# A change to a kernel

A Trainium2 kernel in raw Bass. Each change is traced through the code before it is run; then its result is given, and at the end why.

## The inputs

The reference program's inputs, by name, type and shape:

~~~text
L0_attn_x: float32 [1, 2048, 128]
L0_attn_ln_gamma: float32 [128]
L0_attn_ln_beta: float32 [128]
L0_attn_w_qkv: float32 [128, 384]
L0_attn_b_qkv: float32 [384]
L0_attn_w_out: float32 [128, 128]
L0_attn_b_out: float32 [128]
L0_ffn_ln1_g: float32 [128]
L0_ffn_ln1_b: float32 [128]
L0_ffn_ln2_g: float32 [128]
L0_ffn_ln2_b: float32 [128]
L0_ffn_Wq: float32 [128, 128]
L0_ffn_bq: float32 [128]
L0_ffn_Wk: float32 [128, 128]
L0_ffn_bk: float32 [128]
L0_ffn_Wv: float32 [128, 128]
L0_ffn_bv: float32 [128]
L0_ffn_Wo: float32 [128, 128]
L0_ffn_bo: float32 [128]
L0_ffn_Wr: float32 [128, 8]
L0_ffn_br: float32 [8]
L0_ffn_e_w1: float32 [8, 128, 512]
L0_ffn_e_b1: float32 [8, 512]
L0_ffn_e_w2: float32 [8, 512, 128]
L0_ffn_e_b2: float32 [8, 128]
L1_attn_W_in: float32 [128, 256]
L1_attn_conv_w: float32 [256, 1, 4]
L1_attn_conv_b: float32 [256]
L1_attn_W_x: float32 [256, 40]
L1_attn_W_dt: float32 [8, 256]
L1_attn_b_dt: float32 [256]
L1_attn_A_log: float32 [256, 16]
L1_attn_D: float32 [256]
L1_attn_W_out: float32 [256, 128]
L1_ffn_weight: float32 [128, 128]
L1_ffn_alpha: float32 [1]
L1_ffn_bias: float32 [128]
L2_attn_Wq: float32 [128, 128]
L2_attn_bq: float32 [128]
L2_attn_Wk: float32 [128, 128]
L2_attn_bk: float32 [128]
L2_attn_Wv: float32 [128, 128]
L2_attn_bv: float32 [128]
L2_attn_Wo: float32 [128, 128]
L2_attn_bo: float32 [128]
L2_attn_orf: float32 [32, 8]
L2_ffn_rW1: float32 [64, 128]
L2_ffn_rb1: float32 [64]
L2_ffn_ln_g: float32 [64]
L2_ffn_ln_b: float32 [64]
L2_ffn_rW2: float32 [8, 64]
L2_ffn_rb2: float32 [8]
L2_ffn_qW: float32 [8, 128, 128]
L2_ffn_qb: float32 [8, 128]
L2_ffn_kW: float32 [8, 128, 128]
L2_ffn_kb: float32 [8, 128]
L2_ffn_vW: float32 [8, 128, 128]
L2_ffn_vb: float32 [8, 128]
L2_ffn_oW: float32 [8, 128, 128]
L2_ffn_ob: float32 [8, 128]
L3_attn_conv_w: float32 [4, 1, 128]
L3_attn_conv_b: float32 [128]
L3_attn_Wp: float32 [128, 128]
L3_attn_bp: float32 [128]
L3_attn_Ws: float32 [128, 64]
L3_attn_bs: float32 [64]
L3_attn_A_log: float32 [64]
L3_attn_dt_log: float32 [64]
L3_attn_Wo: float32 [64, 128]
L3_attn_bo: float32 [128]
L3_ffn_W_router: float32 [128, 4]
L3_ffn_W1: float32 [4, 128, 512]
L3_ffn_b1: float32 [4, 512]
L3_ffn_Wo: float32 [512, 128]
L3_ffn_bo: float32 [128]
L3_ffn_ln_gamma: float32 [128]
L3_ffn_ln_beta: float32 [128]
~~~

## The kernel

This version passes the check below. Parts that the changes do not touch are left out, as marked.

~~~python
import concourse.bass as bass
from concourse import mybir
from contextlib import ExitStack
import numpy as np
F32 = mybir.dt.float32
BF16 = mybir.dt.bfloat16
ALU = mybir.AluOpType
ACT = mybir.ActivationFunctionType
X = mybir.AxisListType.X
P = 128
T = 2048
NT = T // P
# ... lines 13 to 46 left out
        self.ps = ctx.enter_context(nc.psum_tensor("psum", [P, 8, 512], F32))
# ... lines 48 to 89 left out
def transpose_tokens(c, pe, src, bank0, done, src_ready=None):
# ... lines 91 to 105 left out
def evacuate(c, act, src_bank, dst, done, first, out_ready, bias=0.0, scale=1.0):
# ... lines 107 to 127 left out
class Attention:
    def __init__(self, c, ctx):
# ... lines 130 to 142 left out
        self.oTs = sb(ctx, "out_channels", [P, 512], F32)
# ... lines 144 to 155 left out
        self.c, self.at, self.buffers = c, at, buffers
        self.filled, self.ones_set = c.sem("attn_filled"), c.sem("attn_ones_set")
    def gpsimd(self):
        g, at = self.c.nc.gpsimd, self.at
# ... lines 160 to 166 left out
        at = self.at
# ... lines 168 to 193 left out
class Span:
# ... lines 195 to 204 left out
    def step_base(self, tile):
        return sum(4 * self.steps(i) for i in range(tile)) if self.causal else tile * (2 * NT)
    def max_base(self, tile):
        return sum(NPAIR * self.chunks(i) for i in range(tile)) if self.causal else tile * (NPAIR * NC)
class Ring:
    BANK0, BANKS = 4, 3
    def __init__(self, span, lead, tiles, routed):
        self.span, self.lead, self.late = span, lead, 2 if span.causal else 1
        self.tiles, self.routed = tiles, routed
        self.orders = [self.fills(i) for i in range(tiles + 1)]
# ... lines 215 to 222 left out
    def due(self, i, s):
        steps = self.span.steps(i)
        g, u = s // steps, s % steps
        names = []
        if u == min(2, steps - 1):
            group, ahead = self.rows_in(g)
            if self.routed or i + ahead < self.tiles:
                names.append(f"rows{group}")
        if i > 0 and s == min(4, 4 * steps - 2):
            names.append("out")
        if self.routed and s == 12:
            names.append("q")
        if self.routed and i > 0 and s in (14, 20):
            names.append("outT" if s == 14 else "proj")
        return names
    def fills(self, i):
        if i == self.tiles:
            return [(0, 0), (0, 1), "out", "outT", "proj"] if self.routed else ["out"]
        steps = 4 * self.span.steps(i)
        order = [(0, 0), (0, 1)]
        for s in range(steps):
            if s + 1 < steps:
                order += [(s + 1, 0), (s + 1, 1)]
            order += self.due(i, s)
        return order
    def place(self, i, name):
        return self.orders[i].index(name)
    def number(self, i, n):
        return self.base[i] + n if isinstance(i, int) else i * self.size + n
    def bank(self, i, n):
        return self.BANK0 + (self.base[i] + n if isinstance(i, int) else n) % self.BANKS
    def free_when(self, i, n):
        return self.number(i, n + 1)
    def read_when(self, i, n):
        return self.number(i, n + 1 + self.BANKS)
def share(n, u, steps):
    return range(u * n // steps, (u + 1) * n // steps)
def attention_loop(c, at, lead, tri=None, routed=None, keys_placed=None):
    nc = c.nc
    G = 4
    tiles = routed.tiles if routed else NT
    span = Span(tri is not None)
    ring = Ring(span, lead, tiles, routed is not None)
    SLOTS = 3
    oT = c.ps[:, 7, :]
    def first_pass_of(i, g):
        ahead, group = divmod(g + lead, G)
        return group, i + ahead
    def exists(tile):
        return routed is not None or tile < tiles
    def each_tile(eng, body):
        if not routed:
            for i in range(tiles):
                body(i)
            return tiles
        for i in range(2 * routed.least_rounds):
            body(i)
        rounds = eng.value_load(routed.rounds[0:1, 0:1], min_val=routed.least_rounds, max_val=tiles // 2)
        for r in range(routed.least_rounds, tiles // 2):
            with eng.If(rounds > r):
                body(2 * r)
                body(2 * r + 1)
        return rounds * 2
    def kx(tile):
        return at.kx[:, tile % 2 if routed else 0]
    def vx(tile):
        return at.v[:, tile % 2 if routed else 0]
    q_loaded = [c.sem(f"attn_q_loaded{k}") for k in range(2)]
    max_loaded = [c.sem(f"attn_max_loaded{g}") for g in range(G)]
    s1_ready, s1_read = c.sem("attn_s1_ready"), c.sem("attn_s1_read")
    s2_ready, s2_read, pv_done = c.sem("attn_s2_ready"), c.sem("attn_s2_read"), c.sem("attn_pv_done")
    negm_ready, mparts_ready = c.sem("attn_negm_ready"), c.sem("attn_mparts_ready")
    first_rows_turned, first_rows_copied = c.sem("attn_first_rows_turned"), c.sem("attn_first_rows_copied")
    oT_copied, oT_filled = c.sem("attn_oT_copied"), c.sem("attn_oT_filled")
    pool_chain, rden_ready, heads_ready = c.sem("attn_pool_chain"), c.sem("attn_rden_ready"), c.sem("attn_heads_ready")
    if routed:
        k_loaded = [[c.sem(f"attn_k_loaded{k}{g}") for g in range(G)] for k in range(2)]
        v_loaded = [c.sem(f"attn_v_loaded{k}") for k in range(2)]
        last_y_stored = c.sem("attn_last_y_stored")
        first_q_turned, first_q_copied = c.sem("attn_first_q_turned"), c.sem("attn_first_q_copied")
        qparts_ready, w_out_loaded, y_stored = c.sem("attn_qparts_ready"), c.sem("attn_w_out_loaded"), c.sem("attn_y_stored")
    QL = 16 * (2 * NR if routed else 2)
    KL = 16 * 2 * 2
    ML = 16 * 2
    VL = KL
    with nc.Block() as block:
        @block.sync
        def _(sp):
            def load_q(tile):
                slot, loaded = tile % SLOTS, q_loaded[tile % 2]
                if routed:
                    sp.wait_ge(qparts_ready, tile + 1)
                    for j in range(2):
                        for r, which in enumerate(PARTS_Q):
                            sp.dma_start(at.q[64 * j + r:64 * j + ROWS:NR, slot, :, :],
                                         routed.qparts[64 * j:64 * j + 64, which, :]).then_inc(loaded, 16)
                else:
                    for j in range(2):
                        sp.dma_start(at.q[64 * j:64 * j + ROWS, slot, :, :],
                                     at.q_dram[j].rearrange("p d r t -> (d r) p t")[:, :, tile * P:(tile + 1) * P]).then_inc(loaded, 16)
            def load_max(g, tile):
                for j in range(2):
                    sp.dma_start(at.q[64 * j + ROWS:64 * j + ROWS + 3, tile % SLOTS, 2 * g:2 * g + 2, :],
                                 at.mrow[6 * j:6 * j + 6, g, :]).then_inc(max_loaded[g], 16)
            def load_later_max(i, g):
                group, ahead = ring.rows_in(g)
                if exists(i + ahead):
                    sp.wait_ge(s2_read, ring.read_when(i, ring.place(i, f"rows{group}")))
                    load_max(group, i + ahead)
            def expert(tile):
                return sp.value_load(routed.expert_of[0:1, tile:tile + 1], min_val=0, max_val=routed.E - 1)
            def load_pair(tile, g, pp, e):
                load_keys(at, sp, tile % 2, e, 2 * g + pp, k_loaded[tile % 2][g])
            def load_group(tile, g, e):
                for pp in range(2):
                    load_pair(tile, g, pp, e)
            def load_values(tile, quarter, e):
                sp.dma_start(at.v[:, tile % 2, 4 * quarter:4 * quarter + 4],
                             routed.v_dram[bass.ds(e, 1), :, 4 * quarter:4 * quarter + 4].rearrange("e p t h d -> (e p) t h d")).then_inc(v_loaded[tile % 2], 16)
            def after_step(i, s):
                sp.wait_ge(s2_read, ring.read_when(i, ring.place(i, (s, 1))))
            def load_w_out(e):
                sp.dma_start(routed.w_out_now[:, :], routed.w_out_dram[bass.ds(e, 1)].rearrange("e p d -> (e p) d")).then_inc(w_out_loaded, 16)
            def tile_loads(i):
                for g in range(G):
                    load_later_max(i, g)
                    if g == 0 and i + 2 < tiles:
                        load_q(i + 2)
            def routed_loads(i):
                this, following, e = expert(i), expert(i + 1), expert(i + 2)
                for g in range(G):
                    load_later_max(i, g)
                    keys_of = (i + 1, 3, following) if g == 0 else (i + 2, g - 1, e)
                    load_pair(keys_of[0], keys_of[1], 0, keys_of[2])
                    after_step(i, 8 * g + 5)
                    if g == 0:
                        sp.wait_ge(pv_done, span.step_base(i) + 4)
                    load_values(i + 1, g, following)
                    if g == 3:
                        load_q(i + 2)
                    after_step(i, 8 * g + 7)
                    load_pair(keys_of[0], keys_of[1], 1, keys_of[2])
                    if g == 3 and i > 0:
                        sp.wait_ge(s2_read, ring.read_when(i, ring.place(i, "proj")))
                        sp.dma_start(routed.y_dram[i], routed.y[:, :]).then_inc(y_stored, 16)
                        load_w_out(this)
            if routed:
                first, second = expert(0), expert(1)
                load_group(0, 0, first)
            load_q(0)
            if routed:
                for g in range(1, G):
                    load_group(0, g, first)
                load_w_out(first)
                for quarter in range(4):
                    load_values(0, quarter, first)
                for g in range(G - 1):
                    load_group(1, g, second)
            load_q(1)
            for g in range(lead - ring.late):
                sp.wait_ge(first_rows_copied, g + 1)
                load_max(g, 0)
            done = each_tile(sp, routed_loads if routed else tile_loads)
            if routed:
                pieces_ahead, pieces_placed = (done + 2) * (KL // 2), done * (KL // 2)
                sp.wait_ge(y_stored, done * 16)
                for g in range(G):
                    sp.wait_ge(max_loaded[g], done * ML + (ML if g < 2 else 0))
                for k in range(2):
                    sp.wait_ge(v_loaded[k], pieces_placed if k else pieces_ahead)
                    for g in range(G):
# ... lines 394 to 399 left out
            else:
                for k in range(2):
                    sp.wait_ge(q_loaded[k], tiles // 2 * QL)
                for g in range(G):
                    sp.wait_ge(max_loaded[g], tiles * ML)
        @block.gpsimd
        def _(pool):
# ... lines 407 to 423 left out
            def split_max(g, tile):
                pool.wait_ge(negm_ready, tile * G + (g + 1))
# ... lines 426 to 437 left out
            def whole_tile(i):
                if routed:
                    routed.load_index(pool, i + 2, i % 2)
                for g in range(G):
# ... lines 442 to 446 left out
                        pool.wait_ge(q_loaded[(i + 1) % 2], ((i + 1) // 2 + 1) * QL)
                        pool.wait_ge(s2_read, ring.read_when(i, ring.place(i, "q")))
                        split_q()
                    if exists(tile):
                        split_max(group, tile)
            done = each_tile(pool, whole_tile)
            if routed:
                for k in range(2):
                    pool.wait_ge(routed.gathered[k], done * 8 + 16)
        @block.tensor
        def _(pe):
            def first_pass(g, unit, tile, halves=(0, 1)):
                chunks = span.chunks(tile)
                pp, chunk = unit // chunks, unit % chunks
                if unit == 0 and 1 in halves:
                    if g == 0:
                        pe.wait_ge(q_loaded[tile % 2], (tile // 2 + 1) * QL)
                    if routed:
                        pe.wait_ge(k_loaded[tile % 2][g], (tile // 2 + 1) * KL)
                    elif tile == 0:
                        pe.wait_ge(keys_placed[g], 16 * 2 * 2)
                pair = 2 * g + pp
                n = g * 2 * chunks + unit
                width = span.width(tile, chunk)
                diagonal = tri is not None and chunk == chunks - 1
                if 1 in halves:
                    pe.wait_ge(s1_read, span.max_base(tile) + (n + 1))
                for j in halves:
                    last = nc.tensor.matmul(c.ps[:, 2 * (n % 2) + j, 0:width], at.q[64 * j:64 * j + ROWS, tile % SLOTS, pair, :],
                                            kx(tile)[64 * j:64 * j + ROWS, pair, chunk * 512:chunk * 512 + width],
                                            start=True, stop=not diagonal)
                if diagonal:
                    for j in halves:
                        last = nc.tensor.matmul(c.ps[:, 2 * (n % 2) + j, width - P:width], c.identb[:, :], tri.query[:, :], start=False, stop=True)
                if 0 in halves:
                    last.then_inc(s1_ready, 1)
            def second_pass(s, halves, i):
                steps = span.steps(i)
                g, u = s // steps, s % steps
                if u == 0 and 0 in halves:
                    pe.wait_ge(max_loaded[g], i * ML + ML)
                kts = span.key_tiles(i, u)
                diagonal = tri is not None and i in kts
                place = [ring.place(i, (s, j)) for j in range(2)]
                for j in halves:
                    pe.wait_ge(s2_read, ring.free_when(i, place[j]))
                for kk, kt in enumerate(kts):
                    for pp in range(2):
                        pair = 2 * g + pp
                        opening, closing = kk == 0 and pp == 0, kt == kts[-1] and pp == 1
                        for j in halves:
                            last = nc.tensor.matmul(c.ps[:, ring.bank(i, place[j]), (2 * kk + pp) * P:(2 * kk + pp + 1) * P],
                                                    kx(i)[64 * j:64 * j + ROWS + 3, pair, kt * P:(kt + 1) * P],
                                                    at.q[64 * j:64 * j + ROWS + 3, i % SLOTS, pair, :],
                                                    start=opening or not diagonal, stop=not diagonal)
                            if closing and not diagonal:
                                last.then_inc(s2_ready, 1)
                if diagonal:
                    kk = len(kts) - 1
                    for j in halves:
                        nc.tensor.matmul(c.ps[:, ring.bank(i, place[j]), 2 * kk * P:(2 * kk + 2) * P], c.identb[:, :],
                                         tri.key[:, :].unsqueeze(1).to_broadcast([P, 2, P]), start=False, stop=True).then_inc(s2_ready, 1)
            def weighted_values(s, i):
                steps = span.steps(i)
                g, u = s // steps, s % steps
                kts = span.key_tiles(i, u)
                for kk, kt in enumerate(kts):
                    for pp in range(2):
                        for j in range(2):
                            m = 2 * pp + j
                            last = nc.tensor.matmul(oT[32 * m:32 * m + HD + 1, g * P:(g + 1) * P], vx(i)[:, kt, 4 * g + m, :],
                                                    at.prob[:, s % 4, j, kk, pp * P:(pp + 1) * P], start=kt == 0, stop=u == steps - 1 and kt == kts[-1])
                last.then_inc(pv_done, 1)
            def turn_rows(g, bank):
                return nc.tensor.transpose(c.ps[:, bank, :].bitcast(BF16)[0:12, 0:P],
                                           at.mparts[:, g, :, :, :].rearrange("p j n a -> p (j n a)"), c.identb[:, :])
            def turn_out(i, n):
                pe.wait_ge(s2_read, ring.free_when(i, n))
                pe.wait_ge(oT_copied, i + 1)
                for g in range(G):
                    last = nc.tensor.transpose(c.ps[:, ring.bank(i, n), g * P:(g + 1) * P], at.oTs[:, g * P:(g + 1) * P], c.ident[:, :])
                last.then_inc(s2_ready, 1)
            def turn_heads(i, n):
                pe.wait_ge(s2_read, ring.free_when(i, n))
                pe.wait_ge(heads_ready, i + 1)
                nc.tensor.transpose(c.ps[:, ring.bank(i, n), 0:P], c.heads[:, 0, :], c.ident[:, :]).then_inc(s2_ready, 1)
            def project(i, n, turned):
                pe.wait_ge(s2_read, ring.free_when(i, n))
                pe.wait_ge(s2_read, ring.read_when(i, turned))
                pe.wait_ge(w_out_loaded, i * 16)
                nc.tensor.matmul(c.ps[:, ring.bank(i, n), 0:P], routed.outT[:, :], routed.w_out_now[:, :], start=True, stop=True).then_inc(s2_ready, 1)
            def side_work(i, g, name):
                n = ring.place(i, name)
                if name == "out":
                    turn_out(i, n)
                elif name == "outT":
                    turn_heads(i, n)
                elif name == "proj":
                    project(i, n, ring.place(i, "outT"))
                elif name == "q":
                    pe.wait_ge(s2_read, ring.free_when(i, n))
                    pe.wait_ge(routed.gathered[i % 2], (i // 2 + 2) * 16)
                    nc.tensor.transpose(c.ps[:, ring.bank(i, n), 0:P], routed.q[:, i % 2, :], c.ident[:, :]).then_inc(s2_ready, 1)
                else:
                    group, ahead = ring.rows_in(g)
                    pe.wait_ge(s2_read, ring.free_when(i, n))
                    pe.wait_ge(mparts_ready, (i + ahead) * G + (group + 1))
                    turn_rows(group, ring.bank(i, n)).then_inc(s2_ready, 1)
            def causal_tile(i):
                steps = span.steps(i)
                last_step = G * steps - 1
                for s in range(G * steps):
                    g, u = s // steps, s % steps
                    group, tile = first_pass_of(i, g)
                    if exists(tile):
                        for unit in share(2 * span.chunks(tile), u, steps):
                            first_pass(group, unit, tile)
                    if s < last_step:
                        second_pass(s + 1, (0, 1), i)
                    for name in ring.due(i, s):
                        side_work(i, g, name)
                    if s == last_step and exists(i + 1):
                        second_pass(0, (0, 1), i + 1)
                    if s == 0 and i > 0:
                        before = G * span.steps(i - 1) - 1
                        pe.wait_ge(s2_read, ring.read_when(i - 1, ring.place(i - 1, (before, 1))))
                        weighted_values(before, i - 1)
                    if s == 2:
                        pe.wait_ge(oT_copied, i + 1)
                        pe.wait_ge(s2_read, ring.read_when(i, ring.place(i, (0, 1))))
                        weighted_values(0, i)
                    if s >= 2:
                        pe.wait_ge(s2_read, ring.read_when(i, ring.place(i, (s - 1, 1))))
                        weighted_values(s - 1, i)
            def values_of(s, i):
                pe.wait_ge(s2_read, ring.read_when(i, ring.place(i, (s, 1))))
                weighted_values(s, i)
            def full_tile(i):
# ... lines 585 to 599 stand in the diff
                        if s + 1 < 2 * NT:
                            second_pass(s + 1, (j,), i)
                    for name in ring.due(i, s):
                        side_work(i, g, name)
                    if s + 1 == 2 * NT and exists(i + 1):
                        second_pass(0, (0, 1), i + 1)
            pe.wait_ge(oT_filled, 1)
            if routed:
                for k in range(2):
                    pe.wait_ge(routed.gathered[k], 16)
                    nc.tensor.transpose(c.ps[:, ring.BANK0 + k, 0:P], routed.q[:, k, :], c.ident[:, :]).then_inc(first_q_turned, 1)
            for g in range(lead):
                for unit in range(2 * span.chunks(0)):
                    first_pass(g, unit, 0)
                if g > 0 and g - 1 < lead - ring.late:
                    if routed and g > 1:
                        pe.wait_ge(first_q_copied, 2)
                    pe.wait_ge(mparts_ready, g)
                    turn_rows(g - 1, ring.BANK0 + 3 - g).then_inc(first_rows_turned, 1)
            pe.wait_ge(first_rows_copied, lead - ring.late)
            second_pass(0, (0, 1), 0)
            done = each_tile(pe, causal_tile if tri else full_tile)
            before = G * span.steps(tiles - 1) - 1
            closed = ring.place(tiles - 1, (before, 1))
            if routed:
# ... lines 625 to 630 stand in the diff
                turn_heads(done, 3)
                project(done, 4, 3)
        @block.scalar
        def _(act):
            def probabilities(s, j, i, n):
                kts = len(span.key_tiles(i, s % span.steps(0 if routed else i)))
                act.wait_ge(s2_ready, ring.number(i, n + 1))
                if j == 0:
                    act.wait_ge(pv_done, span.step_base(i) + (s + 1))
                nc.scalar.activation(at.prob[:, s % 4, j, 0:kts, :].rearrange("p k q -> p (k q)"),
                                     c.ps[:, ring.bank(i, n), 0:kts * 2 * P], ACT.Exp, scale=SCALE).then_inc(s2_read, 1)
            def copy_out_channels(i):
                act.wait_ge(pv_done, span.step_base(i) + 4)
                nc.scalar.activation(at.oTs[:, :], oT, ACT.Copy).then_inc(oT_copied, 1)
            def empty(name, i, n):
                bank = c.ps[:, ring.bank(i, n), :]
                act.wait_ge(s2_ready, ring.number(i, n + 1))
                if name == "out":
                    act.wait_ge(heads_ready, i)
                    nc.scalar.activation(at.out[:, :, :], bank.rearrange("p (h n) -> p h n", n=32)[:, :, 0:HD + 1], ACT.Copy).then_inc(s2_read, 1)
                elif name == "outT":
                    nc.scalar.activation(routed.outT[:, :], bank[:, 0:P], ACT.Copy).then_inc(s2_read, 1)
                elif name == "proj":
                    act.wait_ge(y_stored, i * 16)
                    nc.scalar.activation(routed.y[:, :], bank[:, 0:P], ACT.Copy).then_inc(s2_read, 1)
                elif name == "q":
                    act.wait_ge(qparts_ready, i + 2)
                    nc.scalar.activation(routed.qT[:, :], bank[:, 0:P], ACT.Copy).then_inc(s2_read, 1)
                else:
                    nc.scalar.activation(at.mrow[:, int(name[4]), :], bank.bitcast(BF16)[0:12, 0:P], ACT.Copy).then_inc(s2_read, 1)
            def whole_tile(i):
                for n, name in enumerate(ring.orders[i]):
                    if isinstance(name, str):
# ... lines 664 to 670 stand in the diff
                    act.wait_ge(first_q_turned, k + 1)
                    if k:
                        act.wait_ge(qparts_ready, k)
                    nc.scalar.activation(routed.qT[:, :], c.ps[:, ring.BANK0 + k, 0:P], ACT.Copy).then_inc(first_q_copied, 1)
            for g in range(lead - ring.late):
                act.wait_ge(first_rows_turned, g + 1)
                nc.scalar.activation(at.mrow[:, g, :], c.ps[:, ring.BANK0 + 2 - g, :].bitcast(BF16)[0:12, 0:P], ACT.Copy).then_inc(first_rows_copied, 1)
            done = each_tile(act, whole_tile)
            if routed:
                for j in range(2):
                    probabilities(0, j, done, j)
            copy_out_channels(done)
            empty("out", done, ring.place(tiles, "out"))
            if routed:
                empty("outT", done, 3)
                empty("proj", done, 4)
        @block.vector
        def _(dve):
            v = nc.vector
            def maximum(g, unit, tile):
                chunks = span.chunks(tile)
                pp, chunk = unit // chunks, unit % chunks
                n = g * 2 * chunks + unit
                dve.wait_ge(s1_ready, span.max_base(tile) + (n + 1))
                v.tensor_reduce(at.mx[:, 4 * g + 2 * pp:4 * g + 2 * pp + 2, chunk],
                                c.ps[:, 2 * (n % 2):2 * (n % 2) + 2, 0:span.width(tile, chunk)], X, ALU.max).then_inc(s1_read, 1)
            def finish_max(g, tile):
                chunks = span.chunks(tile)
                dve.wait_ge(s1_read, span.max_base(tile) + ((g + 1) * 2 * chunks + 2))
                v.tensor_reduce(at.negm[:, 4 * g:4 * g + 4], at.mx[:, 4 * g:4 * g + 4, 0:chunks], X, ALU.max, negate=True).then_inc(negm_ready, 1)
            def divided(i, n):
                dve.wait_ge(s2_read, ring.read_when(i, n))
                v.reciprocal(at.rden[:, :], at.out[:, :, HD]).then_inc(rden_ready, 1)
                dve.wait_ge(rden_ready, i)
                dst = c.heads[:, 0:1, :] if routed else c.heads[:, i:i + 1, :]
                v.tensor_tensor(dst.rearrange("p a (h d) -> p (a h) d", d=HD), at.out[:, :, 0:HD],
                                at.rden[:, :].unsqueeze(2).to_broadcast([P, H, HD]), ALU.mult).then_inc(heads_ready, 1)
            def whole_tile(i):
                for g in range(G):
                    group, tile = first_pass_of(i, g)
                    units = range(2 * span.chunks(tile)) if exists(tile) else []
                    for unit in units[:4]:
                        maximum(group, unit, tile)
                    if tri is None and g == 1 and i > 0:
                        divided(i, ring.place(i, "out"))
                    for unit in units[4:]:
                        maximum(group, unit, tile)
                    if exists(tile):
                        finish_max(group, tile)
                if tri is not None and i > 0:
                    divided(i, ring.place(i, "out"))
            v.memset(oT, 1.0).then_inc(oT_filled, 1)
            v.memset(at.start[:, 0:1], 0.0).then_inc(s1_read, 2)
            v.memset(at.start[:, 1:2], 0.0).then_inc(s2_read, ring.BANKS + ring.base[0])
            v.memset(at.start[:, 2:3], 0.0).then_inc(pv_done, 4)
            v.memset(at.start[:, 3:4], 0.0).then_inc(heads_ready, 1)
            v.memset(at.start[:, 4:5], 0.0).then_inc(oT_copied, 1)
            if routed:
                v.memset(at.start[:, 5:6], 0.0).then_inc(y_stored, 16)
                v.memset(at.start[:, 6:7], 0.0).then_inc(s2_ready, ring.base[0])
            for g in range(lead):
                for unit in range(2 * span.chunks(0)):
                    maximum(g, unit, 0)
                finish_max(g, 0)
            done = each_tile(dve, whole_tile)
            divided(done, ring.place(tiles, "out"))
            if not routed:
                dve.wait_ge(heads_ready, tiles + 1)
def l0_attention(c, at, ins, fixed):
    nc = c.nc
    c.layer = "l0a_"
    with ExitStack() as ctx:
        w = c.sb(ctx, "w_qkv", [P, 3 * P], F32)
        w_out = c.sb(ctx, "w_out", [P, P], F32)
        gamma, beta = c.sb(ctx, "gamma", [P, 1], F32), c.sb(ctx, "beta", [P, 1], F32)
        bq, bk = c.sb(ctx, "b_q", [P, 1], F32), c.sb(ctx, "b_k", [P, 1], F32)
        bv, b_out = c.sb(ctx, "b_v", [P, P], F32), c.sb(ctx, "b_out", [P, P], F32)
        b_qkv = ins["L0_attn_b_qkv"]
        pairs = [(w[:, :], ins["L0_attn_w_qkv"]), (w_out[:, :], ins["L0_attn_w_out"]),
                 (gamma[:, :], column(ins["L0_attn_ln_gamma"])), (beta[:, :], column(ins["L0_attn_ln_beta"])),
                 (bv[:, :], row_view(b_qkv[2 * P:3 * P], P)), (b_out[:, :], row_view(ins["L0_attn_b_out"], P))]
        for j in range(2):
            pairs.append((bq[64 * j:64 * j + 64, :], pair_column(b_qkv[0:P])[j]))
            pairs.append((bk[64 * j:64 * j + 64, :], pair_column(b_qkv[P:2 * P])[j]))
        keys_placed = attention_layer(c, at, pairs, [(1e-5, None, None), (1e-5, gamma, beta)],
                                      w[:, 0:P], w[:, P:2 * P], w[:, 2 * P:3 * P], bq, bk, bv, fixed)
        attention_loop(c, at, 3, keys_placed=keys_placed)
        attention_out(c, w_out, b_out, c.n, then_into_x=True)
def attention_layer(c, at, loads, norms, wq, wk, wv, bq, bk, bv, fixed):
    nc = c.nc
    w_loaded, var_ready, std_ready, chain = c.sem("w_loaded"), c.sem("var_ready"), c.sem("std_ready"), c.sem("chain")
    w_ordered = c.sem("w_ordered")
    n_ready, h_ready, hT_psum, hT_ready = c.sem("n_ready"), c.sem("h_ready"), c.sem("hT_psum"), c.sem("hT_ready")
    q_psum, k_psum, v_psum = c.sem("q_psum"), c.sem("k_psum"), c.sem("v_psum")
    v_ready = c.sem("v_ready")
    hi_ready, rest_ready, mid_ready, lo_ready = ([c.sem(f"{n}_ready{m}") for m in "kq"] for n in ("hi", "rest", "mid", "lo"))
    k_stored, q_stored, keys_placed = c.sem("k_stored"), c.sem("q_stored"), [c.sem(f"keys_placed{g}") for g in range(NPAIR // 2)]
    ps = c.ps
    def free(v):
        return v.rearrange("p t d -> p (t d)").bitcast(BF16)
    parts = ((at.hi[:, :], at.mid[:, :], at.lo[:, :]),
             (free(c.a[:, 0:NT // 2, :]), free(c.a[:, NT // 2:, :]), at.q[:, 0:2, :, :].rearrange("p k a q -> p (k a q)")))
    rest = (c.kT, c.qT)
    banks = (4, 0)
    with nc.Block() as block:
        @block.sync
        def _(sp):
            for dst, src in loads:
                sp.dma_start(dst, src, allow_slow_non_contiguous=True).then_inc(w_loaded, 16)
            if fixed:
                fixed.sync(sp)
            part_ready = ([(hi_ready[m], NC) for m in range(2)], [(mid_ready[m], 1) for m in range(2)], [(lo_ready[m], 1) for m in range(2)])
            for which in range(3):
                sp.wait_ge(*part_ready[which][0])
                store_rows(sp, at.k_rows_dram, parts[0][which], ROWS_OF_K[which], k_stored)
                sp.wait_ge(*part_ready[which][1])
                store_rows(sp, at.q_dram, parts[1][which], ROWS_OF_Q[which], q_stored)
            sp.wait_ge(q_stored, 16 * 2 * 3)
            if fixed:
                fixed.sync_end(sp)
        if fixed:
            @block.gpsimd
            def _(pool):
                fixed.gpsimd()
                fixed.wait(pool)
        @block.vector
        def _(dve):
            v = nc.vector
            link = Chain(dve, chain)
            layer_norm_vector(c, dve, link, c.x, c.n, var_ready, std_ready, 1, norms[0][0], n_ready)
            dve.wait_ge(n_ready, NC)
            layer_norm_vector(c, dve, link, c.n, c.a, var_ready, std_ready, 2, norms[1][0], h_ready)
            dve.wait_ge(w_loaded, 16 * len(loads))
            v.tensor_copy(split_pairs(at.wp[:, 1, :]), pair_order(wk)).then_inc(w_ordered, 1)
            v.tensor_copy(split_pairs(at.wp[:, 0, :]), pair_order(wq)).then_inc(w_ordered, 1)
# ... lines 806 to 832 left out
        def _(act):
# ... lines 834 to 840 left out
            for m in range(2):
                act.wait_ge(rest_ready[m], NC)
                nc.scalar.activation(parts[m][1], rest[m], ACT.Copy).then_inc(mid_ready[m], 1)
# ... lines 844 to 887 left out
def l0_ffn(c, at, ins):
# ... lines 889 to 891 left out
    with ExitStack() as ctx:
        w_out, b_out = c.sb(ctx, "w_out", [P, P], F32), c.sb(ctx, "b_out", [P, P], F32)
        with ExitStack() as actx:
# ... lines 895 to 905 left out
            attention_loop(c, at, 4, tri=DiagonalMask(c, actx), keys_placed=keys_placed)
# ... lines 907 to 923 left out
def l0_router(c, ctx, ins, E, mix, bias):
    nc = c.nc
    ps = c.ps
    with ExitStack() as rctx:
# ... lines 928 to 941 left out
        with nc.Block() as block:
# ... lines 943 to 970 left out
            def _(act):
# ... lines 972 to 975 left out
                nc.scalar.activation(bias[:, :], ps[:, 4, 0:E * 4], ACT.Copy).then_inc(b1_ready, 1)
                act.wait_ge(shifted, 1)
                nc.scalar.activation(ex[:, :, :], ex[:, :, :], ACT.Exp).then_inc(exp_ready, 1)
                for k in range(NC):
                    act.wait_ge(mixT_psum, k + 1)
                    nc.scalar.activation(mixT[:, k * 512:(k + 1) * 512], ps[0:E, k, :], ACT.Copy).then_inc(mixT_ready, 1)
# ... lines 982 to 1008 left out
def experts(c, ctx, E, w1_dram, w2_of, bias, mix):
# ... lines 1010 to 1013 left out
    with ExitStack() as ectx:
# ... lines 1015 to 1021 left out
        with nc.Block() as block:
# ... lines 1023 to 1060 left out
            def _(act):
                nc.scalar.activation(start[:, 0:1], bias[:, 0:1], ACT.Copy).then_inc(gelu_done, 4)
# ... lines 1063 to 1089 left out
    done = c.sem("residual_done")
# ... lines 1091 to 1113 left out
def l1_mamba(c, ins):
# ... lines 1115 to 1119 left out
    with ExitStack() as ctx:
# ... lines 1121 to 1126 left out
        with ExitStack() as pctx:
# ... lines 1128 to 1143 left out
            with nc.Block() as block:
# ... lines 1145 to 1174 left out
                def _(act):
# ... lines 1176 to 1182 left out
                    for k in range(NC):
                        act.wait_ge(ssm_psum, k + 1)
                        nc.scalar.activation(ssm[:, k * 512:(k + 1) * 512], ps[0:R + 2 * DS, 4 + k, :], ACT.Copy).then_inc(ssm_ready, 1)
                    act.wait_ge(w_loaded, 16 * len(loads))
                    link(nc.scalar.activation(a[:, :, :], a[:, :, :], ACT.Exp))
                    link(nc.scalar.activation(a[:, :, :], a[:, :, :], ACT.Copy, scale=-1.0))
# ... lines 1189 to 1224 left out
        with nc.Block() as block:
            @block.scalar
            def _(act):
                for k in range(2, NC):
                    for h in range(2):
                        nc.scalar.activation(y[:, h, k * 512:(k + 1) * 512], ps[:, 2 * h + k - 2, :], ACT.Copy).then_inc(y_ready, 1)
# ... lines 1231 to 1262 left out
def mamba_scan(c, ctx, rows, DS, a, dvec, delta, dx, xv):
    nc = c.nc
    ps = c.ps
    TH, S, AHEAD = rows.HALF, 2 * DS, len(rows.buffers)
    U = 4
    with ExitStack() as sctx:
# ... lines 1269 to 1278 left out
        with nc.Block() as block:
# ... lines 1280 to 1287 left out
            def _(act):
                for step in range(2 * S):
# ... lines 1290 to 1293 left out
                    if 2 <= step < S + 2:
                        nc.scalar.activation(carry[:, step - 2:step - 1], u[:, (step - 2) % U, TH - 1:TH], ACT.Copy).then_inc(carried, 1)
                    if step == S + 2:
                        act.wait_ge(added, S)
                        for g in range(2):
                            nc.scalar.activation(dx[:, g, 0:TH], ps[:, 2 * g:2 * g + 2, :].rearrange("p b n -> p (b n)"), ACT.Copy).then_inc(y_copied, 1)
# ... lines 1300 to 1341 left out
def l1_ternary(c, ins):
# ... lines 1343 to 1345 left out
    with ExitStack() as ctx:
# ... lines 1347 to 1354 left out
        with nc.Block() as block:
# ... lines 1356 to 1386 left out
            def _(act):
                act.wait_ge(wT_psum, 1)
                nc.scalar.activation(wT[:, :], ps[:, 6, 0:P], ACT.Copy).then_inc(wT_ready, 1)
                norm.scalar(act, c.nT)
def l2_performer(c, ins):
    nc = c.nc
    c.layer = "l2a_"
    M, G, EPS = 32, 4, 1e-6
    W = 4 * (HD + 1)
    ps = c.ps
    with ExitStack() as ctx:
        b_out, woT = c.sb(ctx, "b_out", [P, P], F32), c.sb(ctx, "woT", [P, P], F32)
        with ExitStack() as fctx:
# ... lines 1400 to 1406 left out
            phik, phiq = c.sb(fctx, "phi_k", [P, 4, H * M], F32), c.sb(fctx, "phi_q", [P, G, T], F32)
            kv, ksum = c.sb(fctx, "kv", [P, G, 4, HD], F32), c.sb(fctx, "k_sums", [P, G, 4, HD], F32)
# ... lines 1409 to 1418 left out
            with nc.Block() as block:
# ... lines 1420 to 1424 left out
                def _(pool):
                    nc.gpsimd.memset(own[:, :, :], 1.0).then_inc(drawn, 1)
                    nc.gpsimd.memset(own4[:, :, :], 1.0).then_inc(drawn, 1)
                    for m, n, step, width in ((own, H, HD, M), (own4, 4, M, HD)):
                        pool.wait_ge(drawn, 2 if m is own else 4)
                        nc.gpsimd.affine_select(out=m[:, :, :], in_=m[:, :, :], compare_op=ALU.is_ge, fill=0.0, base=0,
                                                pattern=[[-step, n], [0, width]], channel_multiplier=1).then_inc(drawn, 1)
                        pool.wait_ge(drawn, 3 if m is own else 5)
# ... lines 1433 to 1438 left out
                def _(pe):
# ... lines 1440 to 1463 left out
                    for t in range(NT):
# ... lines 1465 to 1467 left out
                        for g in range(G):
# ... lines 1469 to 1471 left out
                    def queries(k):
                        for g in range(G):
                            n = k * G + g
# ... lines 1475 to 1479 left out
                    def attend(k):
                        pe.wait_ge(pq_ready, (k + 1) * G)
# ... lines 1482 to 1484 left out
                        for bank, of in ((4 + k, kv), (2 + k % 2, ksum)):
                            for g in range(G):
# ... lines 1487 to 1509 left out
                def _(act):
# ... lines 1511 to 1519 left out
                    for n in range(G * NC):
                        act.wait_ge(pq_psum, n + 1)
                        nc.scalar.activation(phiq[:, n % G, (n // G) * 512:(n // G + 1) * 512], ps[:, n % 2, :], ACT.Exp).then_inc(pq_exp, 1)
                @block.vector
                def _(dve):
# ... lines 1525 to 1553 left out
                    every = own4[:, :, :].unsqueeze(1).to_broadcast([P, G, 4, HD])
                    v.tensor_tensor(kv[:, :, :, :], four[:, :, :, 0:HD], every, ALU.mult).then_inc(kv_ready, 1)
                    v.tensor_tensor(ksum[:, :, :, :], four[:, :, :, HD:HD + 1].to_broadcast([P, G, 4, HD]), every, ALU.mult).then_inc(kv_ready, 1)
# ... lines 1557 to 1568 left out
                    for k in range(NC):
                        for g in range(G):
                            n = k * G + g
# ... lines 1572 to 1581 left out
class Routed:
    def __init__(self, c, ctx, E, K):
        nc, sb = c.nc, c.sb
        self.E = E
        self.tiles = (K * T + E * (P - 1)) // P + 1
        self.listed = self.tiles + 2
# ... lines 1588 to 1603 left out
        self.y_dram = nc.dram_tensor("expert_y_dram", [self.tiles + 1, P, P], F32, kind="Internal").ap()
# ... lines 1605 to 1620 left out
        attention_loop(c, at, 3, routed=rt)
        l2_collect(c, rt, gate, y_row)
def l2_router(c, ins, rt, E, K, gate, slot, row, y_row, fixed):
    nc, ps = c.nc, c.ps
    W = P // 2
    with ExitStack() as ctx:
# ... lines 1627 to 1637 left out
        before, ones = c.sb(ctx, "before", [P, P], F32), c.sb(ctx, "ones", [P, P], F32)
# ... lines 1639 to 1659 left out
        with nc.Block() as block:
# ... lines 1661 to 1667 left out
            def _(pool):
# ... lines 1669 to 1672 left out
                nc.gpsimd.memset(before[:, :], 1.0).then_inc(drawn, 1)
                pool.wait_ge(drawn, DRAWN - 1)
                nc.gpsimd.affine_select(out=before[:, :], in_=before[:, :], compare_op=ALU.is_gt, fill=0.0, base=0,
# ... lines 1676 to 1679 left out
            def _(pe):
# ... lines 1681 to 1703 left out
                nc.tensor.matmul(ps[:, 7, 0:P], before[:, :], chosen, start=True, stop=True)
                nc.tensor.matmul(ps[:, 7, P:2 * P], ones[:, :], chosen, start=True, stop=True)
                nc.tensor.matmul(ps[:, 7, 2 * P:2 * P + 1], before[:, :], ones[:, 0:1], start=True, stop=True).then_inc(rank_psum, 1)
# ... lines 1707 to 1721 left out
            def _(act):
                act.wait_ge(wT_psum, 1)
                nc.scalar.activation(w1T[:, :], ps[:, 4, 0:W], ACT.Copy).then_inc(wT_ready, 1)
                nc.scalar.activation(w2T[:, :], ps[0:W, 4, W:W + E], ACT.Copy).then_inc(wT_ready, 1)
# ... lines 1726 to 1734 left out
                for k in range(NC):
                    act.wait_ge(mixT_psum, k + 1)
                    nc.scalar.activation(mixT[:, k * 512:(k + 1) * 512], ps[0:E, k, :], ACT.Copy).then_inc(mixT_ready, 1)
            @block.vector
            def _(dve):
# ... lines 1740 to 1795 left out
                for n in range(rt.least_rounds, rt.tiles // 2):
# ... lines 1797 to 1815 left out
def l2_prepare(c, at, ins, rt, slot, row):
    nc, ps = c.nc, c.ps
    E, K = rt.E, 2
    with ExitStack() as ctx:
# ... lines 1820 to 1836 left out
        with nc.Block() as block:
# ... lines 1838 to 1880 left out
            def _(pool):
# ... lines 1882 to 1884 left out
                pool.dma_start(rt.y_dram[used:].rearrange("i p d -> p i d"),
                               blank_y[:, :].unsqueeze(1).to_broadcast([P, rt.tiles + 1 - used, P])).then_inc(y_blanked, 16)
# ... lines 1887 to 1930 left out
            def _(act):
                def copy_weights(k, count):
                    act.wait_ge(wT_psum, count)
                    nc.scalar.activation(split_heads(wT[:, k, 0, :]), head_order(ps[:, 6 + k, 0:P]), ACT.Copy).then_inc(wT_ready, 1)
                    nc.scalar.activation(split_pairs(wT[:, k, 1, :]), pair_order(ps[:, 6 + k, P:2 * P]), ACT.Copy).then_inc(wT_ready, 1)
                    nc.scalar.activation(wT[:, k, 2:4, :].rearrange("p n d -> p (n d)"), ps[:, 6 + k, 2 * P:4 * P], ACT.Copy).then_inc(wT_ready, 1)
                def keys(e, k, r):
# ... lines 1938 to 1943 left out
                    nc.scalar.activation(parts[k][1][:, :], rest, ACT.Copy).then_inc(mid_ready, 1)
# ... lines 1945 to 2085 left out
def l3_ffn(c, ins, out):
# ... lines 2087 to 2092 left out
    with ExitStack() as ctx:
# ... lines 2094 to 2108 left out
        with nc.Block() as block:
# ... lines 2110 to 2143 left out
            def _(act):
                norm.scalar(act, c.nT)
                act.wait_ge(hot_psum, 1)
                nc.scalar.activation(hot[:, :], hot_bank, ACT.Copy).then_inc(hot_ready, 1)
# ... lines 2148 to 2171 left out
        with nc.Block() as block:
# ... lines 2173 to 2229 left out
            def _(dve):
# ... lines 2231 to 2238 left out
                def finish(k):
                    sl, tiles = slice(4 * k, 4 * k + 4), range(4 * k, 4 * k + 4)
# ... lines 2241 to 2243 left out
                    for t in tiles:
                        last = v.bn_stats(c.moments[:, t, :], c.n[:, t, :])
                    link(last)
                    for t in tiles:
# ... lines 2248 to 2250 left out
                    for t in tiles:
# ... lines 2252 to 2255 left out
                    for t in tiles:
# ... lines 2257 to 2318 left out
~~~

## The check

Each version is built for the chip and then run in the instruction-level simulator with its race detector on. The run must end, and the outputs must be finite and agree with the reference within bounds. A version can fail by a data race, a semaphore race, a deadlock, NaN or inf, wrong values, a read of memory that it has not written, or a refusal by the build. The simulator fills memory that was never written with NaN and refuses most reads of bytes that still belong to an earlier tile.

## Change 1, to the kernel above

~~~diff
--- before.py
+++ after.py
@@ -585,15 +585,15 @@
                 for s in range(2 * NT):
                     g = s // (NT // 2)
                     group, tile = first_pass_of(i, g)
-                    if s == 0 and i > 0:
-                        values_of(2 * NT - 1, i - 1)
-                    if s == 2:
+                    if s < 2 and i > 0:
+                        values_of(2 * NT - 2 + s, i - 1)
+                    if s == 3:
                         pe.wait_ge(oT_copied, i + 1)
                         if routed:
                             pe.wait_ge(v_loaded[i % 2], (i // 2 + 1) * VL)
                         values_of(0, i)
-                    if s >= 2:
-                        values_of(s - 1, i)
+                    if s >= 3:
+                        values_of(s - 2, i)
                     for j in range(2):
                         if exists(tile):
                             first_pass(group, s % (NT // 2), tile, (1 - j,))
@@ -625,6 +625,8 @@
                 pe.wait_ge(s2_read, ring.read_when(done, closed - ring.size))
             else:
                 pe.wait_ge(s2_read, ring.read_when(tiles - 1, closed))
+            if tri is None:
+                weighted_values(before - 1, tiles - 1)
             weighted_values(before, tiles - 1)
             turn_out(done, ring.place(tiles, "out"))
             if routed:
@@ -664,7 +666,7 @@
                         empty(name, i, n)
                     else:
                         probabilities(name[0], name[1], i, n)
-                    if name == ((1, 1) if tri else (0, 1)) and i > 0:
+                    if name == (1, 1) and i > 0:
                         copy_out_channels(i)
             if routed:
                 for k in range(2):
~~~

### Trace

1. Hunks in order.
 a. `full_tile`: tile i-1's last two weighted-value steps move to s = 0 and 1 of tile i. The `oT_copied` and `v_loaded` waits and `values_of(0, i)` move from s = 2 to s = 3. The steady distance grows from s-1 to s-2. Touches `at.prob` slots, bank 7 (`oT`), `pv_done`, `s2_read`, `at.v`.
 b. PE tail: without `tri`, one more `weighted_values(before - 1, tiles - 1)`.
 c. ACT `whole_tile`: `copy_out_channels(i)` now follows `(1, 1)` in both modes. Touches `at.oTs`, bank 7, `pv_done`, `oT_copied`.

2. Is each step executed exactly once, in order? A full tile has 2*NT = 32 steps. In tile 0, s = 0, 1, 2 issue nothing, s = 3 issues 0 and 1, s = 4 issues 2, s = 17 issues 15, and s = 31 issues 29. Tile 1 issues 30 of tile 0 at s = 0, 31 at s = 1, nothing at s = 2, then 0 and 1 at s = 3. After the last tile `before` = 4*8-1 = 31, so the tail issues 30 and 31. That is 32 `pv_done` increments per tile, matching `tile * (2 * NT)` in `step_base`. The order is still 0..31, so `start=kt == 0` and the closing `stop` fall as before within each group's columns of bank 7.

3. Can a `prob` slot be overwritten before PE reads it? Slots go by s % 4. ACT for step s, j = 0, waits `pv_done` >= base + s + 1. With the initial 4, that means s-3 steps of this tile are done, the last being s-4, which is the previous user of the slot. Step 6 writes slot 2 only after step 2 is counted. j = 1 comes later on ACT behind the same wait, and the increment sits on the last matmul of the step; the Trainium skill states that matmuls complete in program order. The two-step lag only uses more of the four slots. Closed by `act.wait_ge(pv_done, span.step_base(i) + (s + 1))`.

4. Does PE read a slot before it is filled? `values_of` waits `read_when` of `(s, 1)`, the value number + n + 1 + 3, and `s2_read` starts with 3 + base[0]. ACT adds one on each activation in ring order, so that count covers both halves of step s. In the tail the existing wait covers `(31, 1)` of the last tile, which is later in the ring than `(30, 1)`, so both tail reads are filled.

5. Does the longer lag starve ACT in steady state? At iteration s PE has issued values up to s-2 before `second_pass(s + 1)`. Without side entries, `(s+1, 0)` needs the entry three earlier, `(s-1, 1)`, read, and `(s+1, 1)` needs `(s, 0)`. ACT on `(s, 0)` needs value s-4, issued two iterations back. A side entry at s can need `(s, 1)`, or `(s+1, 0)` or `(s+1, 1)` if several are queued; ACT on `(s+1, 0)` needs value s-3, already issued at s-1. `values_of(s-2)` itself needs `(s-2, 1)` read, whose ACT wait is value s-6. No cycle closes.

6. The tile boundary with i = 1, ring indices (0,0)=0, (0,1)=1, (1,0)=2, (1,1)=3, (2,0)=4, (2,1)=5, (3,0)=6, (3,1)=7, then rows=8. ACT on (0,0) needs old value 28, issued at s = 30 of tile 0. ACT on (1,0) needs 29, issued at s = 31. PE at s = 0 issues 30, then second pass (1,0), needing the last entry of tile 0 read, then (1,1), needing index 0. At s = 1 it issues 31 before its second pass; that needs only old (31,1) read, which needs old value 27. ACT then passes (1,1) and reaches the copy, which waits `pv_done` >= 32 + 4, met by value 31. At s = 2 PE's (3,0) needs index 3, (3,1) needs index 4, and rows at index 8 needs index 5; ACT gets there after the copy, needing old value 30 for (2,0). At s = 3 PE waits `oT_copied` >= 2: one from the memset plus this copy. New (4,0) needs value 0, issued at s = 3 before it. Closed, no deadlock.

7. If the copy had stayed after `(0, 1)`, would old 31 still arrive? PE at s = 0 would need only early reads, but (2,1) would wait on (1,0). Placement after `(1, 1)` makes this moot: nothing PE issues before value 31 needs an entry behind the copy. At s = 0 the furthest need is index 0, and value 31 at s = 1 needs the previous tile only.

8. Do bank 7 accesses collide? ACT reads `oT` after all 32 values of tile i-1 are counted, and the next matmul into `oT` is value 0 at s = 3, behind `pe.wait_ge(oT_copied, i + 1)`. The blank iteration s = 2 writes only first-pass banks 0–3 and ring banks 4–6. For i = 0 the initial `oT_copied` of 1 serves, and `oT_filled` orders the memset ahead of PE.

9. Is `oTs` safe, and does "out" still fit? "out" is due at s == min(4, 30) = 4, after the s = 3 wait; its own `oT_copied` wait is already met. The next copy into `oTs` happens on ACT after it has waited `s2_ready` for "out", which signals PE's reads complete. DVE's `divided` waits on that same "out" entry, after four units of g = 1. The first passes feeding g = 1 begin at s = 8, beyond "out" at s = 4, so DVE is not held by anything the change delayed.

10. Routed values buffer. `load_values(i + 1, ...)` writes slot (i+1) % 2, which tile i-1 used; at g == 0 SP waits `pv_done` >= `step_base(i) + 4`, so it includes old 31 even though that is now issued at s = 1. That wait follows `after_step(i, 5)`, later than s = 1 on PE, so it adds no cycle. PE's `v_loaded` wait is now at s = 3, still ahead of value 0, and steps 30 and 31 of i-1 use `vx(i - 1)`, already waited for. Tile i+2's loads cannot start before tile i's values finish, so the `v_loaded` target stays unambiguous.

11. Routed tail. `done` is a register; ACT runs `probabilities(0, j, done, j)`, whose slot 0 needs value 28 of the last tile, issued at its s = 30. Slots 2 and 3 still hold steps 30 and 31. `copy_out_channels(done)` then needs all values, which the added line supplies. Without routing, the last wait of 512 + 4 counts 4 + 16*32, exactly met. `vx(tiles - 1)` takes the same parity for the added step as for the existing final one.

12. Causal mode: the tail is gated by `if tri is None`, `causal_tile` is unaltered, and `(1, 1)` was already its copy point. No new operand shape, name or allocation appears.

13. Semaphore races: `pv_done` still has the DVE start increment and then PE's. Value 0 of tile 0 waits for (0,1) read, and that ACT work itself waits on the start value, so the two sources are ordered.

14. Weighing. Counts, slot reuse, ring progress and the tail all close. The riskiest new access is the later `oT` copy against value 0 of the next tile, closed by the `oT_copied` wait at s == 3 together with the `pv_done` wait in `copy_out_channels`. The forecast is a pass.

Verdict before the run: it passes the check (chance of passing: 93 in 100).

### Result

The version passed the check. It also gave the right result on a Trainium2 chip.

## Why change 1 passed

A near version failed with a data race:

~~~text
PsumBankConflict: PSUM bank conflict (core 0): PE WRITE(psum) and the earlier Activation READ(psum) both use PSUM bank 7, partitions 0-31, and nothing orders them: the earlier instruction is Activation instruction #54 and engine PE is only synchronized with Activation instructions through #53.
Prior Instruction I-12885 : ACT Activation wait:S[l0a_attn_pv_done]>=12 out=[dt.float32@out_channels_set:[[512, 128], [1, 128]]] in=[dt.float32@psum_set+3584:[[4096, 128], [1, 128]], 0, 1, 0] func=ActivationFunctionType.Copy  update:S[l0a_attn_oT_copied]++1
[cut]
~~~

From that version to this one (the hunks that bear on the fault; 5 others are left out):

~~~diff
--- before.py
+++ after.py
@@ -306,5 +306,4 @@
     ML = 16 * 2
     VL = KL
-    COPIES = G if tri is None else 1
     with nc.Block() as block:
         @block.sync
@@ -589,12 +586,13 @@
                     g = s // (NT // 2)
                     group, tile = first_pass_of(i, g)
-                    if s == 0 and i > 0:
-                        values_of(2 * NT - 1, i - 1)
-                    if s == 1 and routed:
-                        pe.wait_ge(v_loaded[i % 2], (i // 2 + 1) * VL)
-                    if s >= 1:
-                        if (s - 1) % (NT // 2) == 0:
-                            pe.wait_ge(oT_copied, i * G + (g_of(s - 1) + 1))
-                        values_of(s - 1, i)
+                    if s < 2 and i > 0:
+                        values_of(2 * NT - 2 + s, i - 1)
+                    if s == 3:
+                        pe.wait_ge(oT_copied, i + 1)
+                        if routed:
+                            pe.wait_ge(v_loaded[i % 2], (i // 2 + 1) * VL)
+                        values_of(0, i)
+                    if s >= 3:
+                        values_of(s - 2, i)
                     for j in range(2):
                         if exists(tile):
@@ -645,7 +645,4 @@
                 act.wait_ge(pv_done, span.step_base(i) + 4)
                 nc.scalar.activation(at.oTs[:, :], oT, ACT.Copy).then_inc(oT_copied, 1)
-            def copy_group(g, i):
-                act.wait_ge(pv_done, span.step_base(i) + (NT // 2 * (g + 1) + 4))
-                nc.scalar.activation(at.oTs[:, g * P:(g + 1) * P], oT[:, g * P:(g + 1) * P], ACT.Copy).then_inc(oT_copied, 1)
             def empty(name, i, n):
                 bank = c.ps[:, ring.bank(i, n), :]
@@ -671,10 +667,6 @@
                     else:
                         probabilities(name[0], name[1], i, n)
-                    if tri is not None and name == (1, 1) and i > 0:
+                    if name == (1, 1) and i > 0:
                         copy_out_channels(i)
-                    if tri is None and name == (0, 1) and i > 0:
-                        copy_group(G - 1, i - 1)
-                    if tri is None and name in ends_of_groups:
-                        copy_group(name[0] // (NT // 2) - 1, i)
             if routed:
                 for k in range(2):
@@ -738,5 +727,5 @@
             v.memset(at.start[:, 2:3], 0.0).then_inc(pv_done, 4)
             v.memset(at.start[:, 3:4], 0.0).then_inc(heads_ready, 1)
-            v.memset(at.start[:, 4:5], 0.0).then_inc(oT_copied, COPIES)
+            v.memset(at.start[:, 4:5], 0.0).then_inc(oT_copied, 1)
             if routed:
                 v.memset(at.start[:, 5:6], 0.0).then_inc(y_stored, 16)
~~~

The easiest place to break is bank 7, where `weighted_values` writes and `copy_out_channels` reads. In this version ACT copies the whole bank once per tile, after `act.wait_ge(pv_done, span.step_base(i) + 4)`: for i = 1 that is 36 = 4 + 32, so all of tile 0 is in. PE writes bank 7 again only at s == 3, behind `pe.wait_ge(oT_copied, i + 1)`: for i = 1 that is 2, the memset's 1 plus this copy. Moving the copy behind `(1, 1)` leaves the ring able to reach value 31 first.

The near version copied each group's columns while PE went on to the next group. Its `copy_group(0, 0)` waits for 8 + 4 = 12, as the message prints. PE's step 8 waited `oT_copied` >= 0*4 + 2 = 2, already met by the starting `COPIES` of 4. That wait guarded the columns to be overwritten, not the copy of the group just finished. So PE's write, likely step 8 of tile 0, is unordered with the read: other columns, same bank, partitions 0-31. The reported sync through #53 fits PE's wait on `(8, 1)`, the exp likely just before copy #54. The rule is the PSUM page's: guard by bank × quadrant, not by address; the message agrees.

The trace in hindsight. The forecast was right. Step 8 decided it: the `oT` copy follows all 32 values, and value 0 of the next tile waits for that copy, so no PE write meets the read in bank 7. Step 6 shows that this wait cannot stall: value 31 goes out at s = 1, before PE needs any entry behind `(1, 1)`. Step 11's 516 against 4 + 16*32 recounts. Step 11's parity remark on the final `vx(tiles - 1)` leans on the existing last call; the run settles it for this input, and the chip result agrees.

To carry over. When a PSUM accumulator's evacuation is moved or split against its next writes, check that the writer's wait count includes the copy in flight on that bank and quadrant, starting increments included; disjoint columns do not make it safe.
